# A change to a kernel

A Trainium2 kernel in Tile. Each change is traced through the code before it is run; then its result is given, and at the end why.

## The inputs

From the reference program:

~~~python
kernel_name = 'mk_adj_resnorm_d2_adj_512_8be6e3'
def setup_inputs(seed: int = 0):
    np.random.seed(seed)
    _w = jnp.asarray
    def _rec_inputs():
        import jax
        import jax.numpy as jnp
        _gk = jax.random.key(seed)
        x = -0.001547 + 1.001 * jax.random.normal(jax.random.fold_in(_gk, 1), (128, 128, 512), jnp.float32)
        _w = (1.0 + jnp.arange(128, dtype=jnp.float32)) ** -0.5
        _w = _w / _w.mean()
        _pij = jnp.clip(0.125 * _w[:, None] * _w[None, :], 0.0, 1.0)
        _a = jax.random.uniform(jax.random.fold_in(_gk, 2), (128, 128)) < _pij
        _a = jnp.logical_or(_a, jnp.swapaxes(_a, -1, -2))
        _a = jnp.logical_or(_a, jnp.eye(128, dtype=bool))
        _af = _a.astype(jnp.float32)
        _af = _af * jax.random.uniform(jax.random.fold_in(_gk, 3), (128, 128), jnp.float32, 0.05, 0.237401)
        adj = _af
        return x, adj
    x, adj = _rec_inputs()
    def _L0_gnn_setup():
        import jax, jax.numpy as jnp
        import numpy as np
        key = jax.random.key(seed)
        k1, k2, k3, k4 = jax.random.split(key, 4)
        B, D, N = (4, 128, 512)
        scale = 1.0 / np.sqrt(2 * D)
        x = jax.random.normal(k1, (B, D, N), dtype=jnp.float32)
        W1 = jax.random.normal(k2, (D, D), dtype=jnp.float32) * scale
        W2 = jax.random.normal(k3, (D, D), dtype=jnp.float32) * scale
        b = jax.random.normal(k4, (D,), dtype=jnp.float32) * scale
        return {'x': x, 'W1': W1, 'W2': W2, 'b': b}
    _L0_gnn_all = _L0_gnn_setup()
    _L0_gnn_in = {k: v for k, v in _L0_gnn_all.items() if k in ('b', )}
    del _L0_gnn_all
    def _L1_gnn_setup():
        import jax, jax.numpy as jnp
        import numpy as np
        B, N, D, H = (16, 1025, 512, 8)
        LN_EPS = 1e-05
        def _make_mask(key, n):
            n_proto = n - 1
            adj = jax.random.bernoulli(key, 0.03, (n_proto, n_proto)).astype(jnp.float32)
            adj = jnp.clip(adj + adj.T + jnp.eye(n_proto, dtype=jnp.float32), 0.0, 1.0)
            mask = jnp.zeros((n, n), dtype=jnp.float32)
            mask = mask.at[0, :].set(1.0).at[:, 0].set(1.0)
            mask = mask.at[1:, 1:].set(adj)
            return mask
        key = jax.random.key(seed)
        ks = jax.random.split(key, 7)
        s = 1.0 / np.sqrt(D)
        return {'x': jax.random.normal(ks[0], (B, N, D), dtype=jnp.float32), 'w_qkv': jax.random.uniform(ks[1], (D, 3 * D), dtype=jnp.float32, minval=-s, maxval=s), 'w_proj': jax.random.uniform(ks[2], (D, D), dtype=jnp.float32, minval=-s, maxval=s), 'b_proj': jnp.zeros((D,), dtype=jnp.float32), 'ln_gamma': jnp.ones((D,), dtype=jnp.float32), 'ln_beta': jnp.zeros((D,), dtype=jnp.float32), 'attn_mask': _make_mask(ks[3], N)}
    _L1_gnn_all = _L1_gnn_setup()
    _L1_gnn_in = {k: v for k, v in _L1_gnn_all.items() if k in ('w_qkv', 'w_proj', 'b_proj', 'ln_gamma', 'ln_beta', )}
    del _L1_gnn_all
    return {
        "x": x,
        "adj": adj,
        "L0_gnn_b": _L0_gnn_in["b"],
        "L1_gnn_w_qkv": _L1_gnn_in["w_qkv"],
        "L1_gnn_w_proj": _L1_gnn_in["w_proj"],
        "L1_gnn_b_proj": _L1_gnn_in["b_proj"],
        "L1_gnn_ln_gamma": _L1_gnn_in["ln_gamma"],
        "L1_gnn_ln_beta": _L1_gnn_in["ln_beta"],
    }
~~~

## The kernel

This version passes the check below.

~~~python
from contextlib import ExitStack
import concourse.bass as bass
import concourse.tile as tile
from concourse import mybir
from concourse.bass import ds, ts
from concourse.masks import make_identity
from concourse._compat import with_exitstack
F32 = mybir.dt.float32
AF = mybir.ActivationFunctionType
ALU = mybir.AluOpType
AX = mybir.AxisListType
@with_exitstack
def kernel_body(
    ctx: ExitStack,
    tc: tile.TileContext,
    x: bass.AP,
    adj: bass.AP,
    l0_b: bass.AP,
    w_qkv: bass.AP,
    w_proj: bass.AP,
    b_proj: bass.AP,
    ln_gamma: bass.AP,
    ln_beta: bass.AP,
    out: bass.AP,
):
    nc = tc.nc
    B, P, D = x.shape
    H = 8
    HD = D // H
    KC = D // P
    G = 4
    GT = G * P
    HT = GT // 2
    HE = D // 2
    NG = B // G
    NP = H // 2
    Q = 4
    QS = P // Q
    LA = 10
    EPS = 1e-5
    SCALE = HD ** -0.5
    const = ctx.enter_context(tc.tile_pool(name="const", bufs=1))
    sb = ctx.enter_context(tc.tile_pool(name="sb", bufs=1))
    small = ctx.enter_context(tc.tile_pool(name="small", bufs=4))
    dram = ctx.enter_context(tc.tile_pool(name="dram", bufs=3, space=bass.MemoryType.DRAM))
    psum = ctx.enter_context(tc.tile_pool(name="psum", bufs=1, space=bass.MemoryType.PSUM))
    pin = tc.keep_in_program_order
    def pe(*args, **kwargs):
        pin(nc.tensor.matmul(*args, **kwargs))
    def tt(eng, dst, a, b, op):
        pin(eng.tensor_tensor(dst, a, b, op))
    adj_sb = const.tile([P, P], F32, name="adj_sb")
    nc.sync.dma_start(out=adj_sb, in_=adj)
    bias0 = const.tile([P, 1], F32, name="bias0")
    nc.sync.dma_start(out=bias0, in_=l0_b.unsqueeze(1))
    xs = {}
    def load(f):
        t = sb.tile([P, D], F32, tag="x", name=f"x_{f}", bufs=4)
        pin(nc.sync.dma_start(out=t, in_=x[f]))
        xs[f] = t
    for f in range(3):
        load(f)
    ident = const.tile([P, P], F32, name="ident")
    make_identity(nc, ident)
    mhalf = const.tile([P, 1], F32, name="mhalf")
    nc.gpsimd.memset(mhalf, -0.5)
    adjT = const.tile([P, P], F32, name="adjT")
    pt0 = psum.tile([P, P], F32, tag="pa", name="pt0")
    pin(nc.tensor.transpose(pt0, adj_sb, ident))
    nc.vector.tensor_copy(adjT, pt0)
    mask = const.tile([P, P], F32, name="mask")
    nc.vector.tensor_scalar(mask, adj_sb, 0.0, -3.0e38, ALU.is_equal, ALU.mult)
    def weight(name, src, col1, col2, width):
        w = const.tile([P, 7, 2, width], F32, name=name)
        rows = src.rearrange("(d c p) e -> d p c e", d=2, p=P)
        for i, d, col in ((0, 0, col1), (3, 0, col2), (1, 1, col1), (2, 1, col2)):
            nc.scalar.dma_start(out=w[:, i], in_=rows[d, :, :, ds(col, width)])
        b11, b21, b22, b12 = (w[:, i] for i in range(4))
        nc.gpsimd.tensor_tensor(w[:, 4], b12, b11, ALU.subtract)
        nc.gpsimd.tensor_tensor(w[:, 6], b22, b12, ALU.subtract)
        nc.gpsimd.tensor_tensor(w[:, 5], b22, w[:, 4], ALU.subtract)
        nc.gpsimd.tensor_tensor(w[:, 3], b21, w[:, 5], ALU.subtract)
        return w
    wqk = weight("wqk", w_qkv, 0, D, D)
    wv = weight("wv", w_qkv, 2 * D, 2 * D + HE, HE)
    wp = weight("wp", w_proj, 0, HE, HE)
    bp_bc = const.tile([P, D], F32, name="bp_bc")
    ga_bc = const.tile([P, D], F32, name="ga_bc")
    be_bc = const.tile([P, D], F32, name="be_bc")
    for t, src in ((be_bc, ln_beta), (bp_bc, b_proj), (ga_bc, ln_gamma)):
        nc.scalar.dma_start(out=t, in_=src.partition_broadcast(P))
    class Unit:
        def __init__(self, name, lefts, mm, out):
            self.name, self.lefts, self.mm, self.out = name, lefts, mm, out
            self.banks, self.snaps = {}, {}
        def product(self, i):
            bank, first = {1: (1, True), 6: (1, False), 7: (1, False), 2: (2, True),
                           5: (3, True), 3: (3, False), 4: (4, True)}[i]
            if first:
                self.banks[bank] = psum.tile(
                    [P, 2, HT], F32, tag=f"b{bank}", name=f"b{bank}_{self.name}"
                )
            self.mm(self.banks[bank], i - 1, self.lefts[i], first)
        def snap(self, k):
            t = sb.tile([P, 2, HT], F32, tag=f"u{k}", name=f"u{k}_{self.name}")
            pin(nc.scalar.copy(t, self.banks[1]))
            self.snaps[k] = t
        def result(self, half, col):
            bank, k = {(0, 0): (2, 1), (0, 1): (3, 2), (1, 0): (4, 3), (1, 1): (3, 3)}[half, col]
            pin(
                nc.vector.tensor_tensor(
                    self.out[half, col], self.banks[bank], self.snaps[k], ALU.add
                )
            )
    def left_sums(name, a11, a12, a21, a22):
        s = [
            sb.tile([P, 2, HT], F32, tag=f"{name[0]}s{k}", name=f"s{k}_{name}") for k in range(1, 5)
        ]
        return dict(zip((1, 2, 3, 4, 5, 6, 7), (a11, a12, s[3], a22, s[0], s[1], s[2]))), (
            (s[0], a21, a22, ALU.add),
            (s[1], s[0], a11, ALU.subtract),
            (s[2], a11, a21, ALU.subtract),
            (s[3], a12, s[1], ALU.subtract),
        )
    def run_sums(sums):
        for dst, a, b, op in sums:
            tt(nc.gpsimd, dst, a, b, op)
    def weight_stationary(w, cols):
        def mm(bank, i, left, first):
            for k in range(2):
                for c in range(2):
                    pe(
                        bank[:, k],
                        lhsT=w[:, i, c, ds(cols + k * P, P)],
                        rhs=left[:, c],
                        start=first and k == 0 and c == 0,
                        stop=True,
                        skip_group_check=True,
                    )
        return mm
    def tokens_stationary(w):
        def mm(bank, i, left, first):
            for k in range(2):
                for c in range(2):
                    pe(
                        bank[:, k],
                        lhsT=left[:, c, ts(k, P)],
                        rhs=w[:, i, c],
                        start=first and k == 0 and c == 0,
                        stop=True,
                        skip_group_check=True,
                    )
        return mm
    stat_of = {}
    def bn(src, mv, k):
        st = small.tile([P, 6], F32, tag="st", name=f"st_{k}_{mv.name}")
        pin(nc.vector.bn_stats(st, src))
        pin(nc.vector.bn_aggr(mv[:, k], st))
    def finish_stats(mv, keys):
        if not keys:
            return
        cols = slice(min(k for k, _ in keys), max(k for k, _ in keys) + 1)
        n = cols.stop - cols.start
        rs = small.tile([P, 3], F32, tag="rs", name=f"rs_{mv.name}")
        pin(nc.gpsimd.tensor_scalar(rs[:, cols], mv[:, cols, 1], EPS, None, ALU.add))
        tt(nc.gpsimd, rs[:, cols], rs[:, cols], mhalf.to_broadcast([P, n]), ALU.pow)
        sh = small.tile([P, 3], F32, tag="sh", name=f"sh_{mv.name}")
        pin(
            nc.vector.scalar_tensor_tensor(
                sh[:, cols], mv[:, cols, 0], -1.0, rs[:, cols], ALU.mult, ALU.mult
            )
        )
        for k, key in keys:
            stat_of[key] = rs[:, k : k + 1], sh[:, k : k + 1]
    def normalize(dst, src, key):
        rs, sh = stat_of.pop(key)
        pin(nc.scalar.activation(dst, src, AF.Identity, bias=sh, scale=rs))
    pas, rr, x1s, xts, x1T, spill = {}, {}, {}, {}, {}, {}
    def l0_mm(f):
        pas[f] = psum.tile([P, D], F32, tag="pa", name=f"pa_{f}")
        pe(pas[f], lhsT=adjT, rhs=xs[f], start=True, stop=True)
    def l0_max(f):
        amax = small.tile([P, 1], F32, tag="amax", name=f"amax_{f}")
        pin(nc.vector.tensor_reduce(amax, pas.pop(f), AX.X, ALU.max))
        rr[f] = small.tile([P, 1], F32, tag="r", name=f"r_{f}")
        pin(nc.vector.tensor_scalar(rr[f], amax, bias0, 0.0, ALU.add, ALU.max))
    def l0_add(f):
        pin(nc.scalar.activation(xs[f], xs[f], AF.Identity, bias=rr.pop(f)))
    def l0_norm(f):
        x1s[f] = sb.tile([P, D], F32, tag="x1", name=f"x1_{f}", bufs=2)
        normalize(x1s[f], xs.pop(f), ("y", f))
    def l0_transpose(f):
        g, j = divmod(f, G)
        if j == 0:
            xts[g] = sb.tile([P, Q, KC, G, QS], F32, tag="xt", name=f"xt_{g}")
        pin(
            nc.vector.transpose(
                xts[g][:, :, :, j].rearrange("p q c b -> p c q b"),
                x1s[f].rearrange("p (c q a) -> p c q a", c=KC, q=Q),
            )
        )
    def l0_move(g, part):
        if part == 0:
            x1T[g] = sb.tile([P, KC, G, Q, QS], F32, tag="x1T", name=f"x1T_{g}", bufs=2)
        for i in range(2 * part, 2 * part + 2):
            for q in range(Q):
                pin(
                    nc.sync.dma_start(
                        out=x1T[g][ds(q * QS, QS), :, :, i], in_=xts[g][ds(i * QS, QS), q]
                    )
                )
    def l0_spill(f):
        t = x1s.pop(f)
        tt(nc.gpsimd, t, t, be_bc, ALU.add)
        spill[f] = dram.tile([P, D], F32, tag="spill", name=f"spill_{f}", bufs=24)
        pin(nc.sync.dma_start(out=spill[f], in_=t))
    x_lefts, qk, vs = {}, {}, {}
    def x_sums(g):
        t = x1T.pop(g).rearrange("p c j i b -> p c (j i b)")
        blocks = [t[:, ds(2 * d, 2), ds(h * HT, HT)] for h in range(2) for d in range(2)]
        x_lefts[g], sums = left_sums(f"x_{g}", *blocks)
        run_sums(sums)
    def qk_unit(g, q):
        for h in range(2):
            qk[g, q, h] = sb.tile([P, 2, 2, HT], F32, tag="qk", name=f"qk_{g}_{q}_{h}", bufs=6)
        out = {(h, c): qk[g, q, h][:, c] for h in range(2) for c in range(2)}
        return Unit(f"qk_{g}_{q}", x_lefts[g], weight_stationary(wqk, 2 * q * P), out)
    def v_unit(g):
        for h in range(2):
            vs[g, h] = sb.tile([P, 2, D], F32, tag="v", name=f"v_{g}_{h}", bufs=3)
        out = {(h, c): vs[g, h][:, :, ds(c * HE, HE)] for h in range(2) for c in range(2)}
        return Unit(f"v_{g}", x_lefts.pop(g), tokens_stationary(wv), out)
    pss, prob, psums, pT, pos, oT = {}, {}, {}, {}, {}, {}
    def place(b):
        g, j = divmod(b, G)
        return g, j // 2, j % 2
    def scores(b):
        g, h, jj = place(b)
        pss[b] = [
            psum.tile([P, NP, P], F32, tag=f"pss{par}", name=f"pss{par}_{b}") for par in range(2)
        ]
        for pr in range(NP):
            for par in range(2):
                t = qk[g, pr // 2, h][ds(par * HD, HD), :, pr % 2, ts(jj, P)]
                pe(pss[b][par][:, pr], lhsT=t[:, 0], rhs=t[:, 1], start=True, stop=True)
    def softmax_max(b):
        s = sb.tile([P, 2, NP, P], F32, tag="s", name=f"s_{b}")
        for par in range(2):
            pin(
                nc.vector.scalar_tensor_tensor(
                    s[:, par],
                    pss[b][par],
                    SCALE,
                    mask.unsqueeze(1).to_broadcast([P, NP, P]),
                    ALU.mult,
                    ALU.add,
                )
            )
        del pss[b]
        prob[b] = s.rearrange("p a h m -> p (a h) m")
        nmax = small.tile([P, H], F32, tag="nmax", name=f"nmax_{b}")
        pin(nc.vector.tensor_reduce(nmax, prob[b], AX.X, ALU.max, negate=True))
        return nmax
    def softmax_exp(b, nmax):
        psums[b] = small.tile([P, H], F32, tag="sums", name=f"sums_{b}")
        for i in range(H):
            pin(
                nc.scalar.activation(
                    prob[b][:, i],
                    prob[b][:, i],
                    AF.Exp,
                    bias=nmax[:, i : i + 1],
                    accum_out=psums[b][:, i : i + 1],
                )
            )
    def softmax_div(b):
        rec = small.tile([P, H], F32, tag="rec", name=f"rec_{b}")
        pin(nc.vector.reciprocal(rec, psums.pop(b)))
        p = prob[b]
        tt(nc.vector, p, p, rec.unsqueeze(2).to_broadcast([P, H, P]), ALU.mult)
    def prob_transpose(b):
        u = sb.tile([P, Q, H, QS], F32, tag="pu", name=f"pu_{b}")
        pin(
            nc.vector.transpose(
                u.rearrange("p q h b -> p h q b"),
                prob.pop(b).rearrange("p h (q a) -> p h q a", q=Q),
            )
        )
        return u
    def prob_move(b, u):
        hop = dram.tile([Q, QS, Q, H * QS], F32, tag="hop", name=f"hop_{b}")
        pin(
            nc.sync.dma_start(
                out=hop.rearrange("i a q f -> (i a) (q f)"), in_=u.rearrange("p q h b -> p (q h b)")
            )
        )
        pT[b] = sb.tile([P, Q, H, QS], F32, tag="pT", name=f"pT_{b}")
        for q in range(Q):
            pin(
                nc.sync.dma_start(
                    out=pT[b][ds(q * QS, QS)].rearrange("a i h b -> a i (h b)"),
                    in_=hop[:, :, q].rearrange("i a f -> a i f"),
                )
            )
    def attend(b):
        g, h, jj = place(b)
        v, t = vs[g, h], pT.pop(b)
        pos[b] = psum.tile([P, NP, P], F32, tag="po", name=f"po_{b}")
        for pr in range(NP):
            for par in range(2):
                pe(
                    pos[b][ds(par * HD, HD), pr],
                    lhsT=v[:, jj, ds((2 * pr + par) * HD, HD)],
                    rhs=t[:, :, par * NP + pr],
                    start=True,
                    stop=True,
                )
    def attend_copy(b):
        g, h, jj = place(b)
        if jj == 0:
            oT[g, h] = sb.tile([P, KC, HT], F32, tag="oT", name=f"oT_{g}_{h}", bufs=3)
        pin(nc.scalar.copy(oT[g, h][:, :, ts(jj, P)], pos.pop(b)))
    o_lefts, os_ = {}, {}
    def o_sums(g):
        blocks = [oT[g, h][:, ds(2 * d, 2)] for h in range(2) for d in range(2)]
        o_lefts[g], sums = left_sums(f"o_{g}", *blocks)
        run_sums(sums)
    def o_unit(g):
        for h in range(2):
            os_[g, h] = sb.tile([P, 2, D], F32, tag="o", name=f"o_{g}_{h}", bufs=3)
        out = {(h, c): os_[g, h][:, :, ds(c * HE, HE)] for h in range(2) for c in range(2)}
        return Unit(f"o_{g}", o_lefts.pop(g), tokens_stationary(wp), out)
    zs, xr = {}, {}
    def o_of(b):
        g, h, jj = place(b)
        return os_[g, h][:, jj]
    def tail_bias(b):
        tt(nc.gpsimd, o_of(b), o_of(b), bp_bc, ALU.add)
    def tail_reload(b):
        xr[b] = sb.tile([P, D], F32, tag="xr", name=f"xr_{b}", bufs=2)
        pin(nc.sync.dma_start(out=xr[b], in_=spill.pop(b)))
    def tail_inner(b):
        zs[b] = sb.tile([P, D], F32, tag="z", name=f"z_{b}", bufs=2)
        normalize(zs[b], o_of(b), ("o", b))
    def tail_residual(b):
        tt(nc.gpsimd, zs[b], zs[b], ga_bc, ALU.mult)
        tt(nc.gpsimd, zs[b], zs[b], o_of(b), ALU.add)
        tt(nc.gpsimd, zs[b], zs[b], xr.pop(b), ALU.add)
    def tail_outer(b):
        z = zs.pop(b)
        normalize(z, z, ("z", b))
        pin(nc.sync.dma_start(out=out[b], in_=z))
    units = {}
    for g in range(NG):
        units[G * (g - 1)] = (qk_unit, g, 0)
        units[G * (g - 1) + 1] = (qk_unit, g, 1)
        units[G * (g - 1) + 2] = (v_unit, g)
        units[G * (g + 1) + 3 if g < NG - 1 else B + 2] = (o_unit, g)
    TL = 2 * G + 1
    batch_at = lambda step: [step - TL] if 0 <= step - TL < B else []
    ok = lambda b: 0 <= b < B
    before = None
    for s in range(-LA, B + TL + 2):
        g, j = divmod(s, G)
        f = s + LA
        cur = None
        if s in units:
            make, *which = units[s]
            cur = make(*which)
        ta, tb, tcs = batch_at(s), batch_at(s - 1), batch_at(s - 2)
        mv = small.tile([P, 3, 2], F32, tag="mv", name=f"mv_{s + LA}")
        keys = []
        if ok(s):
            scores(s)
        if ok(f):
            l0_mm(f)
        if before:
            before.snap(3)
            before.result(1, 1)
        for b in tcs:
            tail_outer(b)
        if s > -LA and ok(f + 2):
            load(f + 2)
        for b in ta:
            tail_bias(b)
            tail_reload(b)
        if ok(f - 1):
            l0_norm(f - 1)
        for b in tb:
            tail_inner(b)
        if ok(s):
            nmax = softmax_max(s)
        if before:
            before.result(1, 0)
        for b in tb:
            tail_residual(b)
        if cur:
            cur.product(1)
            cur.snap(1)
            cur.product(2)
        if ok(s):
            softmax_exp(s, nmax)
        if cur:
            cur.result(0, 0)
        if ok(f):
            l0_max(f)
            l0_add(f)
        if ok(f - 1):
            l0_transpose(f - 1)
        if before:
            before.product(3)
            before.result(0, 1)
        if ok(f - 1):
            if (f - 1) % G == G - 1:
                l0_move((f - 1) // G, 0)
            l0_spill(f - 1)
        if ok(s - 1):
            attend(s - 1)
            attend_copy(s - 1)
        if j == 1 and 0 <= g - 1 < NG:
            o_sums(g - 1)
        if j == 3 and 0 <= g + 2 < NG:
            x_sums(g + 2)
        if cur:
            cur.product(6)
            cur.snap(2)
            cur.product(5)
        for b in ta:
            bn(o_of(b), mv, 1)
            keys.append((1, ("o", b)))
        if ok(s):
            softmax_div(s)
            u = prob_transpose(s)
            prob_move(s, u)
        if ok(f - 1) and (f - 1) % G == G - 1:
            l0_move((f - 1) // G, 1)
        if cur:
            cur.product(4)
            cur.product(7)
        for b in tb:
            bn(zs[b], mv, 2)
            keys.append((2, ("z", b)))
        if ok(f):
            bn(xs[f], mv, 0)
            keys.append((0, ("y", f)))
        finish_stats(mv, keys)
        before = cur
_INS = [
    "x",
    "adj",
    "L0_gnn_b",
    "L1_gnn_w_qkv",
    "L1_gnn_w_proj",
    "L1_gnn_b_proj",
    "L1_gnn_ln_gamma",
    "L1_gnn_ln_beta",
]
_OUTS = [((128, 128, 512), "float32")]
def kernel(**inputs):
    import numpy as _np
    import concourse.bacc as _bacc
    import concourse.tile as _tile
    from concourse import mybir as _mybir
    from concourse.bass_utils import run_bass_kernel_spmd as _run
    nc = _bacc.Bacc("TRN2", target_bir_lowering=False, num_devices=1)
    arrays, args = {}, []
    for name in _INS:
        a = _np.ascontiguousarray(inputs[name])
        arrays[f"in_{name}_dram"] = a
        args.append(
            nc.dram_tensor(
                f"in_{name}_dram", a.shape, _mybir.dt.from_np(a.dtype), kind="ExternalInput"
            ).ap()
        )
    for i, (shape, dtype) in enumerate(_OUTS):
        dt = _mybir.dt.from_np(_np.dtype(dtype))
        args.append(nc.dram_tensor(f"out_{i}_dram", shape, dt, kind="ExternalOutput").ap())
    with _tile.TileContext(nc) as tc:
        kernel_body(tc, *args)
    r = _run(nc, [arrays], core_ids=[0])
    got = tuple(r.results[0][f"out_{i}_dram"] for i in range(len(_OUTS)))
    return got[0]
~~~

## The check

Each version is built for the chip and then run in the instruction-level simulator with its race detector on. The run must end, and the outputs must be finite and agree with the reference within bounds. A version can fail by a data race, a semaphore race, a deadlock, NaN or inf, wrong values, a read of memory that it has not written, or a refusal by the build. The simulator fills memory that was never written with NaN and refuses most reads of bytes that still belong to an earlier tile. Tile gives a tile its slot at its first write; tiles of one tag take their slots in the order in which the code first writes them, while other ready work may be reordered; a deadlock over slots is found when the kernel is built.

## Change 1, to the kernel above

~~~diff
--- before.py
+++ after.py
@@ -50,45 +50,59 @@
     def tt(eng, dst, a, b, op):
         pin(eng.tensor_tensor(dst, a, b, op))
     adj_sb = const.tile([P, P], F32, name="adj_sb")
-    nc.sync.dma_start(out=adj_sb, in_=adj)
+    pin(nc.sync.dma_start(out=adj_sb, in_=adj))
     bias0 = const.tile([P, 1], F32, name="bias0")
-    nc.sync.dma_start(out=bias0, in_=l0_b.unsqueeze(1))
+    pin(nc.sync.dma_start(out=bias0, in_=l0_b.unsqueeze(1)))
+    def broadcast(name, src):
+        t = const.tile([P, D], F32, name=name)
+        pin(nc.scalar.dma_start(out=t, in_=src.partition_broadcast(P)))
+        return t
+    be_bc = broadcast("be_bc", ln_beta)
+    bp_bc = broadcast("bp_bc", b_proj)
+    ga_bc = broadcast("ga_bc", ln_gamma)
     xs = {}
+    FIRST = ("x", "x", "x", "x", "z", "z", "xr", "xr")
     def load(f):
-        t = sb.tile([P, D], F32, tag="x", name=f"x_{f}", bufs=4)
+        tag = FIRST[f] if f < len(FIRST) else "x"
+        t = sb.tile([P, D], F32, tag=tag, name=f"x_{f}", bufs=4 if tag == "x" else 2)
         pin(nc.sync.dma_start(out=t, in_=x[f]))
         xs[f] = t
-    for f in range(3):
+    def weight_load(w, src, col1, col2, cols, width):
+        rows = src.rearrange("(d c p) e -> d p c e", d=2, p=P)
+        for i, d, col in ((0, 0, col1), (3, 0, col2), (1, 1, col1), (2, 1, col2)):
+            pin(
+                nc.sync.dma_start(
+                    out=w[:, i, :, ds(cols, width)], in_=rows[d, :, :, ds(col + cols, width)]
+                )
+            )
+    def weight_sums(w, cols, width):
+        t = w[:, :, :, ds(cols, width)]
+        b11, b21, b22, b12 = (t[:, i] for i in range(4))
+        tt(nc.gpsimd, t[:, 4], b12, b11, ALU.subtract)
+        tt(nc.gpsimd, t[:, 6], b22, b12, ALU.subtract)
+        tt(nc.gpsimd, t[:, 5], b22, t[:, 4], ALU.subtract)
+        tt(nc.gpsimd, t[:, 3], b21, t[:, 5], ALU.subtract)
+    WQK = [P, 7, 2, D]
+    wqk = sb.tile(WQK, F32, tag="wqk", name="wqk")
+    wv = const.tile([P, 7, 2, HE], F32, name="wv")
+    wp = const.tile([P, 7, 2, HE], F32, name="wp")
+    for f in range(4):
+        load(f)
+    weight_load(wqk, w_qkv, 0, D, 0, HE)
+    load(4)
+    weight_load(wqk, w_qkv, 0, D, HE, HE)
+    for f in range(5, 8):
         load(f)
     ident = const.tile([P, P], F32, name="ident")
     make_identity(nc, ident)
     mhalf = const.tile([P, 1], F32, name="mhalf")
-    nc.gpsimd.memset(mhalf, -0.5)
+    pin(nc.gpsimd.memset(mhalf, -0.5))
     adjT = const.tile([P, P], F32, name="adjT")
-    pt0 = psum.tile([P, P], F32, tag="pa", name="pt0")
+    pt0 = psum.tile([P, P], F32, tag="po", name="pt0")
     pin(nc.tensor.transpose(pt0, adj_sb, ident))
-    nc.vector.tensor_copy(adjT, pt0)
+    pin(nc.vector.tensor_copy(adjT, pt0))
     mask = const.tile([P, P], F32, name="mask")
-    nc.vector.tensor_scalar(mask, adj_sb, 0.0, -3.0e38, ALU.is_equal, ALU.mult)
-    def weight(name, src, col1, col2, width):
-        w = const.tile([P, 7, 2, width], F32, name=name)
-        rows = src.rearrange("(d c p) e -> d p c e", d=2, p=P)
-        for i, d, col in ((0, 0, col1), (3, 0, col2), (1, 1, col1), (2, 1, col2)):
-            nc.scalar.dma_start(out=w[:, i], in_=rows[d, :, :, ds(col, width)])
-        b11, b21, b22, b12 = (w[:, i] for i in range(4))
-        nc.gpsimd.tensor_tensor(w[:, 4], b12, b11, ALU.subtract)
-        nc.gpsimd.tensor_tensor(w[:, 6], b22, b12, ALU.subtract)
-        nc.gpsimd.tensor_tensor(w[:, 5], b22, w[:, 4], ALU.subtract)
-        nc.gpsimd.tensor_tensor(w[:, 3], b21, w[:, 5], ALU.subtract)
-        return w
-    wqk = weight("wqk", w_qkv, 0, D, D)
-    wv = weight("wv", w_qkv, 2 * D, 2 * D + HE, HE)
-    wp = weight("wp", w_proj, 0, HE, HE)
-    bp_bc = const.tile([P, D], F32, name="bp_bc")
-    ga_bc = const.tile([P, D], F32, name="ga_bc")
-    be_bc = const.tile([P, D], F32, name="be_bc")
-    for t, src in ((be_bc, ln_beta), (bp_bc, b_proj), (ga_bc, ln_gamma)):
-        nc.scalar.dma_start(out=t, in_=src.partition_broadcast(P))
+    pin(nc.vector.tensor_scalar(mask, adj_sb, 0.0, -3.0e38, ALU.is_equal, ALU.mult))
     class Unit:
         def __init__(self, name, lefts, mm, out):
             self.name, self.lefts, self.mm, self.out = name, lefts, mm, out
@@ -122,9 +136,9 @@
             (s[2], a11, a21, ALU.subtract),
             (s[3], a12, s[1], ALU.subtract),
         )
-    def run_sums(sums):
+    def run_sums(sums, eng=None):
         for dst, a, b, op in sums:
-            tt(nc.gpsimd, dst, a, b, op)
+            tt(eng or nc.gpsimd, dst, a, b, op)
     def weight_stationary(w, cols):
         def mm(bank, i, left, first):
             for k in range(2):
@@ -151,33 +165,30 @@
                         skip_group_check=True,
                     )
         return mm
+    NC = 6
     stat_of = {}
     def bn(src, mv, k):
         st = small.tile([P, 6], F32, tag="st", name=f"st_{k}_{mv.name}")
         pin(nc.vector.bn_stats(st, src))
         pin(nc.vector.bn_aggr(mv[:, k], st))
     def finish_stats(mv, keys):
-        if not keys:
+        n = len(keys)
+        if n == 0:
             return
-        cols = slice(min(k for k, _ in keys), max(k for k, _ in keys) + 1)
-        n = cols.stop - cols.start
-        rs = small.tile([P, 3], F32, tag="rs", name=f"rs_{mv.name}")
-        pin(nc.gpsimd.tensor_scalar(rs[:, cols], mv[:, cols, 1], EPS, None, ALU.add))
-        tt(nc.gpsimd, rs[:, cols], rs[:, cols], mhalf.to_broadcast([P, n]), ALU.pow)
-        sh = small.tile([P, 3], F32, tag="sh", name=f"sh_{mv.name}")
-        pin(
-            nc.vector.scalar_tensor_tensor(
-                sh[:, cols], mv[:, cols, 0], -1.0, rs[:, cols], ALU.mult, ALU.mult
-            )
-        )
-        for k, key in keys:
+        sh = small.tile([P, NC], F32, tag="sh", name=f"sh_{mv.name}")
+        pin(nc.vector.tensor_scalar(sh[:, :n], mv[:, :n, 0], -1.0, None, ALU.mult))
+        rs = small.tile([P, NC], F32, tag="rs", name=f"rs_{mv.name}")
+        pin(nc.gpsimd.tensor_scalar(rs[:, :n], mv[:, :n, 1], EPS, None, ALU.add))
+        tt(nc.gpsimd, rs[:, :n], rs[:, :n], mhalf.to_broadcast([P, n]), ALU.pow)
+        tt(nc.gpsimd, sh[:, :n], sh[:, :n], rs[:, :n], ALU.mult)
+        for k, key in enumerate(keys):
             stat_of[key] = rs[:, k : k + 1], sh[:, k : k + 1]
     def normalize(dst, src, key):
         rs, sh = stat_of.pop(key)
         pin(nc.scalar.activation(dst, src, AF.Identity, bias=sh, scale=rs))
     pas, rr, x1s, xts, x1T, spill = {}, {}, {}, {}, {}, {}
-    def l0_mm(f):
-        pas[f] = psum.tile([P, D], F32, tag="pa", name=f"pa_{f}")
+    def l0_mm(f, tag="pa"):
+        pas[f] = psum.tile([P, D], F32, tag=tag, name=f"pa_{f}")
         pe(pas[f], lhsT=adjT, rhs=xs[f], start=True, stop=True)
     def l0_max(f):
         amax = small.tile([P, 1], F32, tag="amax", name=f"amax_{f}")
@@ -187,7 +198,10 @@
     def l0_add(f):
         pin(nc.scalar.activation(xs[f], xs[f], AF.Identity, bias=rr.pop(f)))
     def l0_norm(f):
-        x1s[f] = sb.tile([P, D], F32, tag="x1", name=f"x1_{f}", bufs=2)
+        if f == 2 * G - 1:
+            x1s[f] = sb.tile([P, KC, P], F32, tag="pT", name=f"x1_{f}").rearrange("p c b -> p (c b)")
+        else:
+            x1s[f] = sb.tile([P, D], F32, tag="x1", name=f"x1_{f}", bufs=2)
         normalize(x1s[f], xs.pop(f), ("y", f))
     def l0_transpose(f):
         g, j = divmod(f, G)
@@ -199,6 +213,14 @@
                 x1s[f].rearrange("p (c q a) -> p c q a", c=KC, q=Q),
             )
         )
+    def l0_transpose_pe(f):
+        g, j = divmod(f, G)
+        if j == 0:
+            x1T[g] = sb.tile([P, KC, G, Q, QS], F32, tag="x1T", name=f"x1T_{g}", bufs=2)
+        ps = psum.tile([P, KC, P], F32, tag=f"pss{j % 2}", name=f"pt_{f}")
+        for c in range(KC):
+            pin(nc.tensor.transpose(ps[:, c], x1s[f][:, ts(c, P)], ident))
+        pin(nc.scalar.copy(x1T[g][:, :, j].rearrange("p c i b -> p c (i b)"), ps))
     def l0_move(g, part):
         if part == 0:
             x1T[g] = sb.tile([P, KC, G, Q, QS], F32, tag="x1T", name=f"x1T_{g}", bufs=2)
@@ -219,7 +241,7 @@
         t = x1T.pop(g).rearrange("p c j i b -> p c (j i b)")
         blocks = [t[:, ds(2 * d, 2), ds(h * HT, HT)] for h in range(2) for d in range(2)]
         x_lefts[g], sums = left_sums(f"x_{g}", *blocks)
-        run_sums(sums)
+        return sums
     def qk_unit(g, q):
         for h in range(2):
             qk[g, q, h] = sb.tile([P, 2, 2, HT], F32, tag="qk", name=f"qk_{g}_{q}_{h}", bufs=6)
@@ -330,70 +352,133 @@
             os_[g, h] = sb.tile([P, 2, D], F32, tag="o", name=f"o_{g}_{h}", bufs=3)
         out = {(h, c): os_[g, h][:, :, ds(c * HE, HE)] for h in range(2) for c in range(2)}
         return Unit(f"o_{g}", o_lefts.pop(g), tokens_stationary(wp), out)
+    def last_load():
+        w = sb.tile(WQK, F32, tag="wqk", name="wlast")[:, :2].rearrange("p a b e -> p (a b) e")
+        pin(nc.sync.dma_start(out=w, in_=w_proj.rearrange("(c p) e -> p c e", p=P)))
+        return w
+    def last_project(b, w):
+        g, h, jj = place(b)
+        pp = psum.tile([P, D], F32, tag="pa", name=f"pp_{b}")
+        for c in range(KC):
+            pe(pp, lhsT=oT[g, h][:, c, ts(jj, P)], rhs=w[:, c], start=c == 0, stop=c == KC - 1)
+        if jj == 0:
+            t = sb.tile([P, 2, 2, HT], F32, tag="qk", name=f"o_{g}_{h}", bufs=6)
+            os_[g, h] = t.rearrange("p a b e -> p a (b e)")
+        return pp
     zs, xr = {}, {}
     def o_of(b):
         g, h, jj = place(b)
         return os_[g, h][:, jj]
     def tail_bias(b):
-        tt(nc.gpsimd, o_of(b), o_of(b), bp_bc, ALU.add)
+        if place(b)[0] < NG - 1:
+            tt(nc.gpsimd, o_of(b), o_of(b), bp_bc, ALU.add)
     def tail_reload(b):
-        xr[b] = sb.tile([P, D], F32, tag="xr", name=f"xr_{b}", bufs=2)
+        tag, bufs = ("xr", 2) if b < B - 2 * G else ("x", 4)
+        xr[b] = sb.tile([P, D], F32, tag=tag, name=f"xr_{b}", bufs=bufs)
         pin(nc.sync.dma_start(out=xr[b], in_=spill.pop(b)))
     def tail_inner(b):
-        zs[b] = sb.tile([P, D], F32, tag="z", name=f"z_{b}", bufs=2)
+        tag = "z" if b < B - 2 * G or b % 2 else "x1"
+        zs[b] = sb.tile([P, D], F32, tag=tag, name=f"z_{b}", bufs=2)
         normalize(zs[b], o_of(b), ("o", b))
-    def tail_residual(b):
-        tt(nc.gpsimd, zs[b], zs[b], ga_bc, ALU.mult)
-        tt(nc.gpsimd, zs[b], zs[b], o_of(b), ALU.add)
-        tt(nc.gpsimd, zs[b], zs[b], xr.pop(b), ALU.add)
+    def tail_residual(b, eng):
+        tt(eng, zs[b], zs[b], ga_bc, ALU.mult)
+        tt(eng, zs[b], zs[b], o_of(b), ALU.add)
+        tt(eng, zs[b], zs[b], xr.pop(b), ALU.add)
     def tail_outer(b):
         z = zs.pop(b)
         normalize(z, z, ("z", b))
         pin(nc.sync.dma_start(out=out[b], in_=z))
-    units = {}
-    for g in range(NG):
+    units = {-3: (qk_unit, 0, 0), -2: (qk_unit, 0, 1), -1: (v_unit, 0)}
+    for g in range(1, NG):
         units[G * (g - 1)] = (qk_unit, g, 0)
-        units[G * (g - 1) + 1] = (qk_unit, g, 1)
-        units[G * (g - 1) + 2] = (v_unit, g)
-        units[G * (g + 1) + 3 if g < NG - 1 else B + 2] = (o_unit, g)
-    TL = 2 * G + 1
-    batch_at = lambda step: [step - TL] if 0 <= step - TL < B else []
+        units[G * (g - 1) + 2] = (qk_unit, g, 1)
+        units[G * (g - 1) + 3] = (v_unit, g)
+    for g in range(NG - 1):
+        units[G * (g + 1) + 1] = (o_unit, g)
+    l0_at = {s: [s + LA] for s in range(-1, B - LA)}
+    l0_at.update({-8: [0], -7: [1], -6: [2], -5: [3], -4: [4], -3: [5, 6, 7], -2: [8]})
+    l0_banks = {6: "pss0", 7: "po"}
+    tail_at = {b + 2 * G - 1: [b] for b in range(B - 3 * G + 2)}
+    tail_at.update(
+        {
+            B - 4: [B - 11, B - 10],
+            B - 3: [B - 9],
+            B - 2: [B - 4, B - 6],
+            B - 1: [B - 3, B - 5],
+            B: [B - 2, B - 8],
+            B + 1: [B - 1, B - 7],
+        }
+    )
     ok = lambda b: 0 <= b < B
     before = None
-    for s in range(-LA, B + TL + 2):
+    for s in range(-8, B + 4):
         g, j = divmod(s, G)
-        f = s + LA
+        fs, ns = l0_at.get(s, []), l0_at.get(s - 1, [])
         cur = None
+        if s == -3:
+            xsums = x_sums(0)
         if s in units:
             make, *which = units[s]
             cur = make(*which)
-        ta, tb, tcs = batch_at(s), batch_at(s - 1), batch_at(s - 2)
-        mv = small.tile([P, 3, 2], F32, tag="mv", name=f"mv_{s + LA}")
+        ta, tb, tcs = (tail_at.get(t, []) for t in (s, s - 1, s - 2))
+        mv = small.tile([P, NC, 2], F32, tag="mv", name=f"mv_{s + LA}")
         keys = []
+        late = j == 3
+        def transposes():
+            for n in ns:
+                if n >= G:
+                    l0_transpose(n)
+        def add_beta():
+            for n in ns:
+                l0_spill(n)
+        if s == B - 5:
+            wlast = last_load()
+        if s == -5:
+            weight_load(wv, w_qkv, 2 * D, 2 * D + HE, 0, HE)
+        if s == -4:
+            weight_load(wp, w_proj, 0, HE, 0, HE)
         if ok(s):
             scores(s)
-        if ok(f):
-            l0_mm(f)
+        for f in fs:
+            l0_mm(f, l0_banks.get(f, "pa"))
         if before:
             before.snap(3)
             before.result(1, 1)
         for b in tcs:
             tail_outer(b)
-        if s > -LA and ok(f + 2):
-            load(f + 2)
+        if s == -3:
+            load(8)
+            load(9)
+        elif s > -3 and fs and ok(fs[-1] + 2):
+            load(fs[-1] + 2)
+        for b in ta:
+            tail_reload(b)
+        for n in ns:
+            l0_norm(n)
+            if n < G:
+                l0_transpose_pe(n)
+        for b in tb:
+            tail_inner(b)
+        if s == -7:
+            weight_sums(wqk, 0, HE)
+        if s == -5:
+            weight_sums(wqk, HE, HE)
+        if s == -3:
+            weight_sums(wv, 0, HE)
+        if s == -1:
+            weight_sums(wp, 0, HE)
+        if ok(s):
+            nmax = softmax_max(s)
+        if s == -3:
+            run_sums(xsums, nc.vector)
+        if before:
+            before.result(1, 0)
+        if j == 0 and 0 < g + 1 < NG:
+            run_sums(xsums[2:3])
         for b in ta:
             tail_bias(b)
-            tail_reload(b)
-        if ok(f - 1):
-            l0_norm(f - 1)
         for b in tb:
-            tail_inner(b)
-        if ok(s):
-            nmax = softmax_max(s)
-        if before:
-            before.result(1, 0)
-        for b in tb:
-            tail_residual(b)
+            tail_residual(b, nc.gpsimd if s < B else nc.vector)
         if cur:
             cur.product(1)
             cur.snap(1)
@@ -402,47 +487,61 @@
             softmax_exp(s, nmax)
         if cur:
             cur.result(0, 0)
-        if ok(f):
+        for f in fs:
             l0_max(f)
             l0_add(f)
-        if ok(f - 1):
-            l0_transpose(f - 1)
+        if not late:
+            transposes()
         if before:
             before.product(3)
             before.result(0, 1)
-        if ok(f - 1):
-            if (f - 1) % G == G - 1:
-                l0_move((f - 1) // G, 0)
-            l0_spill(f - 1)
+        if j == 0 and 0 < g + 1 < NG:
+            run_sums(xsums[3:])
+        if j == 2 and 0 < g + 2 < NG:
+            l0_move(g + 2, 0)
+        if not late:
+            add_beta()
         if ok(s - 1):
             attend(s - 1)
             attend_copy(s - 1)
-        if j == 1 and 0 <= g - 1 < NG:
+            if s > B - G:
+                pp = last_project(s - 1, wlast)
+        if j == 0 and 0 <= g - 1 < NG - 1:
             o_sums(g - 1)
-        if j == 3 and 0 <= g + 2 < NG:
-            x_sums(g + 2)
         if cur:
             cur.product(6)
             cur.snap(2)
             cur.product(5)
         for b in ta:
-            bn(o_of(b), mv, 1)
-            keys.append((1, ("o", b)))
+            if b < B - G:
+                bn(o_of(b), mv, len(keys))
+                keys.append(("o", b))
         if ok(s):
             softmax_div(s)
             u = prob_transpose(s)
             prob_move(s, u)
-        if ok(f - 1) and (f - 1) % G == G - 1:
-            l0_move((f - 1) // G, 1)
+        if j == 2 and 0 < g + 2 < NG:
+            l0_move(g + 2, 1)
+        if s > B - G and ok(s - 1):
+            tt(nc.vector, o_of(s - 1), pp, bp_bc, ALU.add)
+            bn(o_of(s - 1), mv, len(keys))
+            keys.append(("o", s - 1))
+        if late:
+            transposes()
         if cur:
             cur.product(4)
             cur.product(7)
         for b in tb:
-            bn(zs[b], mv, 2)
-            keys.append((2, ("z", b)))
-        if ok(f):
-            bn(xs[f], mv, 0)
-            keys.append((0, ("y", f)))
+            bn(zs[b], mv, len(keys))
+            keys.append(("z", b))
+        for f in fs:
+            bn(xs[f], mv, len(keys))
+            keys.append(("y", f))
+        if j == 3 and 0 < g + 2 < NG:
+            xsums = x_sums(g + 2)
+            run_sums(xsums[:2])
+        if late:
+            add_beta()
         finish_stats(mv, keys)
         before = cur
 _INS = [
~~~

### Trace

1. Hunks in order.
 - Setup: DMAs are pinned; broadcasts come first; `load` maps x_4, x_5 to tag "z" and x_6, x_7 to "xr"; weights split into `weight_load`/`weight_sums`; `wqk` moves to sb tag "wqk"; pt0 moves to PSUM tag "po".
 - `run_sums` takes an engine; stats widen to `NC = 6` and are packed by `len(keys)`.
 - `l0_mm` takes a tag; x1_7 goes into tag "pT"; `l0_transpose_pe` uses pss0/pss1; `x_sums` returns its list.
 - `last_load` reuses "wqk"; `last_project` uses "pa" and "qk"; the tail uses "x" and "x1" for late batches.
 - New tables `units`, `l0_at`, `tail_at`; the loop is reordered over s = -8..131.

2. Do the frames all run once? `l0_at` gives s=-8..-4 → 0..4, -3 → 5,6,7, -2 → 8, then s → s+10 for -1..117, so 9..127. Loads: 0..7 up front, 8 and 9 at s=-3, 10 at -2, f+2 afterwards. Load 8 needs the slot of x_0, normalized at s=-7. Load 12 at s=0 needs x_8, normalized at s=-1. Four "x" slots hold f-1..f+2.

3. Prologue PSUM. "pa" holds pas_0..pas_5 in turn. At s=-3 pas_6 takes pss0, last used by pt_2 at s=-5, and pas_7 takes po after pt0. `scores(0)` comes at s=0, after the `l0_max` reads at s=-3. The eight tags pa, b1–b4, pss0, pss1, po are still eight banks. The four transposes into one bank do not accumulate, so bit clearing costs nothing.

4. Does `l0_transpose_pe` give the old layout? The old move sends xts[i*32+a, q, c, j, b] to x1T[q*32+a, c, j, i, b], with token i*32+b. The PE path yields ps[feature, c, token], copied through "p c i b -> p c (i b)". These are identical. Groups 0 (PE, s=-7..-4) and 1 (DVE, frame 4 at -3, frames 5–7 at -2) finish before `x_sums(0)` at -3 and `l0_move(1,·)` at -2. In general, frame 4g+3 is transposed at s=4g-6, where j=2, just before `l0_move(g,0)`.

5. x1 slots at s=-2: x1_5 and x1_6 take the two "x1" slots (x1_4 spilled at -3), and x1_7 takes pT, 2048 bytes inside 4096. pT[0] is first written at s=0, after x1_7's spill.

6. Weights. Columns 0..255 are summed at s=-7, and `qk_unit(0,0)` reads exactly `cols = 0`, k = 0,1, at -3. Columns 256..511 are summed at -5 and read at -2. wv is loaded at -5, summed at -3, used at -1; wp is loaded at -4, summed at -1, used at s=5. Slot 3 is overwritten last, after b12 is read for slot 4.

7. Can `x_sums(g)` overwrite left sums still in use? At s=-1 `v_unit(0)` pops x_lefts[0] first; products 6, 5, 4, 7 precede `run_sums(xsums[:2])`. At s=0 `xsums[2:3]` comes after product 7, and `xsums[3:]` after `before.product(3)`. The new unit's product 6 and 5 are at s=0, product 7 at its end, product 3 at s=1. Each sum is written before its reader and after its old reader. At s=-3 all four run on `nc.vector`, with x1T[0] complete.

8. Middle units: step 4(g-1) qk 0, +1 `o_unit(g-2)`, +2 qk 1, +3 v. There is no collision. qk has six slots: (g,0,·) raises live tiles to six; (g,1,0) is written at +2, after the j=1 scores freed half 0; (g,1,1) follows `scores` at +3. vs[g,0] is written at 4g-1 and vs[g,1] at 4g, into slots freed by 4g-2 and the spare. oT[G] is read through s=4G+5; oT[G+1,0] uses the third slot and oT[G+1,1] waits until 4G+7. os[g,1] is read until 4g+11 and os[g+2,0] is written at 4g+13.

9. Tail coverage: b=0..117 at b+7, then 124:[117,118], 125:[119], 126:[124,122], 127:[125,123], 128:[126,120], 129:[127,121]. All 128 appear once; the last outer is s=131, inside `range(-8, B + 4)`. Batch 122 at s=126 follows `before.result(1, 0)` of `o_unit(30)` made at s=125. For 124..127 the "o" stats are made at b+1 and popped at b+3; rs and sh have four buffers. At most four keys occur in the tail steps (s=127, 128), below six.

10. z slots at the end: 124,122 use x1; 125,123 z; 126,120 x1; 127,121 z. Each pair's predecessor has its output DMA issued earlier. xr on "x" holds four.

11. Does "xr" overflow at s=124? xr_116 is live until `tail_residual(116)` at s=124, while reloads of 117 and 118 are emitted earlier in that step, with two slots. So reload 118 holds the SP queue until that residual. What does it need? `tail_inner(116)` on ACT, stats from s=123, and `tail_bias(117)`, `tail_bias(118)` on GpSimd, whose o tiles are complete. Its z slot needs z_114's output, issued at s=123. None needs a later SP instruction, so this is a stall without a cycle. At s=125 reload 119 waits on residual 117 in the same way; z_118 needs output 116, issued before the reload.

12. `last_load` at s=123 waits for wqk's last reader, `before.product(3)` of `qk_unit(31,1)`, emitted later in that step. PE needs scores(123) and v products 1 and 2, hence ACT's `before.snap(3)`, and VectorE's `before.result(1, 1)`, which reads the bank that product 3 adds to. Again nothing later on SP. This closes provided pins order each engine separately; the definition of `keep_in_program_order` is not printed.

13. `last_project`: oT chunk c is head pair pr=c, features pr*128+par*64, matching `"(c p) e -> p c e"`. wlast reads only the written four chunks. The add has one PSUM input, and pas_127 left "pa" long before. The o tile views a 4096-byte qk slot as [P,2,512].

14. Stats: `-mean` on VectorE, times rs on GpSimd, all SBUF; only `:n` is read. Space: the wqk move adds nothing and no large buffer is new. DRAM spill keeps about 17 live.

15. No fault was found. The riskiest new accesses are the SP waits on slots freed by later-emitted work, `last_load` and reload 118. They are closed by product 3 and `tail_residual(b, nc.gpsimd if s < B else nc.vector)` depending on nothing behind them on SP. The forecast is a pass, with a build-time deadlock as the residual risk.

Verdict before the run: it passes the check (chance of passing: 77 in 100).

### Result

The version passed the check. It also gave the right result on a Trainium2 chip.

## Why change 1 passed

A near version deadlocked:

~~~text
DeadlockException: Deadlock detected!
Tile o_30_1_17676 (needed by I-17811, InstTensorTensor from kernel.py::125) is waiting for a slot of tag 'o' of pool 'sb' (bufs=3); all of that tag's slots are held by o_29_1_17241, o_30_0_17675, o_31_0_17746.
If the tiles on a line above must be live at the same time, raise bufs= for their tag or give some of them another tag.
  line 576, in kernel: with _tile.TileContext(nc) as tc:
~~~

From that version to this one:

~~~diff
--- before.py
+++ after.py
@@ -363,5 +363,6 @@
             pe(pp, lhsT=oT[g, h][:, c, ts(jj, P)], rhs=w[:, c], start=c == 0, stop=c == KC - 1)
         if jj == 0:
-            os_[g, h] = sb.tile([P, 2, D], F32, tag="o", name=f"o_{g}_{h}", bufs=3)
+            t = sb.tile([P, 2, 2, HT], F32, tag="qk", name=f"o_{g}_{h}", bufs=6)
+            os_[g, h] = t.rearrange("p a b e -> p a (b e)")
         return pp
     zs, xr = {}, {}
~~~

The tightest place is the "o" tag (`bufs=3`) at s=126. There `before.result(1, 1)` first writes o_30_1, while o_29_1 still serves batch 119 and o_30_0 serves batches 120 and 121. The third slot is o_29_0's, last read by `tail_residual(117)` at s=125.

The line that keeps it free is `t = sb.tile([P, 2, 2, HT], F32, tag="qk", ...)`: o_31_0 takes a "qk" slot. At s=125 only group 31's four qk tiles are live of six, since `scores(123)` was group 30's last read. o_31_0 and o_31_1 fit in the other two.

In the near version o_31_0 had tag "o" and was first written at s=125 by `tt(nc.vector, o_of(s - 1), pp, bp_bc, ALU.add)`, a step ahead of o_30_1. The message lists o_29_1, o_30_0 and o_31_0 as holders.

The cycle, likely, since the message names only slots: `tail_bias(122)` needs o_30_1 and stands on GpSimd ahead of `tail_residual(119)`, the last reader of o_29_1. The rule comes from the code and message: where pins fix each engine's order, a slot must not depend on a release queued behind an instruction that needs the waiting tile.

The trace in hindsight. The pass was reached without the decisive check. Step 13 says "the o tile views a 4096-byte qk slot", but does not count free qk slots or why "o" would not do; step 8 counts "o" for middle groups.

Step 11 holds: `B - 2 * G` is 120, so xr_116 to xr_119 use tag "xr" with two slots, and z_116 to z_119 use tag "z". Reload 118 therefore waits for `tail_residual(116)` and reload 119 for `tail_residual(117)`, and step 15 rightly names the first of these waits.

Step 9's "(s=127, 128)" omits s=125, also four keys.

Step 12 rests on unprinted `keep_in_program_order`; the pass settles its `last_load` wait in the build.

To carry over. When a change adds a tile to a tag whose slots are already all used in steady state, recount that tag's live tiles at the last trips in first-write order, and check that the release needed is not queued behind an instruction that needs the waiting tile.
